# A change to a kernel

A Trainium2 kernel in raw Bass. Each change is traced through the code before it is run; then its result is given, and at the end why.

## The inputs

From the reference program:

~~~python
kernel_name = 'mk_sandwich_d1_jaxref_r4_687e42'
~~~

The reference program's inputs, by name, type and shape:

~~~text
L0_attn_x: float32 [8, 512, 256]
L0_attn_W_in: float32 [1088, 256]
L0_attn_dw_weight: float32 [512, 4]
L0_attn_dw_bias: float32 [512]
L0_attn_W_bc: float32 [4096, 512]
L0_attn_W_out: float32 [256, 512]
L0_attn_skip: float32 [512]
L0_attn_A_log: float32 [32, 32]
L0_attn_dt_bias: float32 [32]
L0_ffn_W1: float32 [1024, 256]
L0_ffn_b1: float32 [1024]
L0_ffn_W2: float32 [256, 1024]
L0_ffn_b2: float32 [256]
~~~

## The kernel

This version passes the check below. Parts that the changes do not touch are left out, as marked.

~~~python
from contextlib import ExitStack
import concourse.bass as bass
from concourse import mybir
F32 = mybir.dt.float32
ALU = mybir.AluOpType
ACT = mybir.ActivationFunctionType
AX = mybir.AxisListType
P = 128
B, T, D = 8, 512, 256
TT = T // P
KD = D // P
DI = 512
KI = DI // P
H, N, DH = 32, 32, 16
HP = P // N
HG = H // HP
NJ = 4
TAPS = 4
FF = 1024
KF = FF // P
C = 64
NC = T // C
PAIRS = NC // 2
# ... lines 24 to 29 left out
    def __init__(self, ctx, nc, name, per, step=1, credited=True):
        self.sem, self.per, self.step = ctx.enter_context(nc.semaphore(name)), per, step
        self.given = per if credited else 0
    def at(self, b, item):
        return (b * self.per + self.given + item + 1) * self.step
class Own:
    def __init__(self, sem):
        self.sem, self.n = sem, 0
    def one(self):
        self.n += 1
        return 1
# ... lines 41 to 44 left out
def project(nc, a, dram):
    with ExitStack() as ctx:
        def sb(name, shape):
            return ctx.enter_context(nc.sbuf_tensor(name, shape, F32))
        def sem(name):
            return ctx.enter_context(nc.semaphore(name))
        ident = sb("p_ident", [P, P])
        w_in = sb("w_in", [P, KD, 2 * DI + 2 * H])
# ... lines 53 to 77 left out
        ps_x = [ctx.enter_context(nc.psum_tensor(f"ps_x{k}", [P, T], F32)) for k in range(KD)]
        BANKS = 3
        ps_w = [ctx.enter_context(nc.psum_tensor(f"ps_w{k}", [P, T], F32)) for k in range(BANKS)]
        ps_l = ctx.enter_context(nc.psum_tensor("ps_l", [P, T], F32))
        ps_u = [ctx.enter_context(nc.psum_tensor(f"ps_u{k}", [P, T], F32)) for k in range(2)]
        def sig(name, per, step=1, credited=True):
            return Signal(ctx, nc, "p_" + name, per, step, credited)
# ... lines 85 to 114 left out
        with nc.Block() as block:
# ... lines 116 to 131 left out
                    sp.dma_start(dram["valT"][b], val.ap()).then_inc(val_stored.sem, val_stored.step)
# ... lines 133 to 151 left out
            def _(pe):
# ... lines 153 to 155 left out
                def transpose_xn(b):
                    pe.wait_ge(xn_ready.sem, xn_ready.at(b, TT - 1))
                    pe.wait_ge(xnT_ready.sem, xnT_ready.at(b, -1))
                    for k in range(KD):
                        for t in range(TT):
                            mm = pe.transpose(ps_x[k][:, t * P:(t + 1) * P], xn[:, t, k * P:(k + 1) * P], ident.ap())
                    mm.then_inc(xT_made.sem, xT_made.step)
                def tile(b, i):
# ... lines 164 to 170 left out
                    for k in range(KD):
                        mm = pe.matmul(ps_w[i % BANKS].ap(), w_in[:, k, col:col + P], xnT[:, k, :],
                                       start=(k == 0), stop=(k == KD - 1))
                    mm.then_inc(tile_made.sem, tile_made.step)
                def body(b, last):
                    pe.wait_ge(xnT_ready.sem, xnT_ready.at(b, KD - 1))
                    pe.wait_ge(logit_ready.sem, logit_ready.at(b, -1))
                    for k in range(KD):
                        mm = pe.matmul(ps_l[0:2 * H, :], w_in[:, k, 2 * DI:2 * DI + 2 * H], xnT[:, k, :],
# ... lines 180 to 186 left out
                    for t in range(TT):
                        pe.wait_ge(val_ready.sem, val_ready.at(b, KI - 1))
                        pe.wait_ge(u_ready.sem, u_ready.at(b, t - 2))
                        for k in range(KI):
                            mm = pe.transpose(ps_u[t % 2][:, k * P:(k + 1) * P], val[:, k, t * P:(t + 1) * P], ident.ap())
# ... lines 192 to 244 left out
            def _(dve):
# ... lines 246 to 254 left out
                def layernorm(b):
# ... lines 256 to 260 left out
                    for t in range(TT):
                        ins = dve.bn_aggr(mv[:, t, :], stats[:, t, :])
# ... lines 263 to 270 left out
                def convolve(b, taps_):
                    for k in taps_:
                        for i in range(KI):
# ... lines 274 to 279 left out
                            else:
                                ins = dve.scalar_tensor_tensor(out=conv[:, i, :], in0=src, scalar=taps[:, i, k:k + 1],
# ... lines 282 to 322 left out
                def body(b, last):
# ... lines 324 to 332 left out
                    for i in range(KI):
                        dve.wait_ge(val_ready.sem, val_ready.at(b, i))
                        dve.scalar_tensor_tensor(out=svg[:, i, :], in0=val[:, i, :], scalar=skip[:, i:i + 1],
                                                 in1=gate[:, i, :], op0=ALU.mult, op1=ALU.mult).then_inc(svg_ready.sem, svg_ready.step)
# ... lines 337 to 344 left out
def mix(nc, a, dram):
    LAST = HG - 1
    HALF = HG // 2
    SEG = NJ * HP * T // P
    STEPS = C // HALF
    with ExitStack() as ctx:
        def sb(name, shape):
            return ctx.enter_context(nc.sbuf_tensor("m_" + name, shape, F32))
        def ps(name):
            return ctx.enter_context(nc.psum_tensor("m_ps_" + name, [P, T], F32))
        def sem(name):
            return ctx.enter_context(nc.semaphore("m_" + name))
        def sig(name, per, step=1, credited=True):
            return Signal(ctx, nc, "m_" + name, per, step, credited)
        ident = sb("ident", [P, P])
        head_sum = sb("head_sum", [P, N])
        causal = sb("causal", [P, C])
        carry = sb("carry", [P, NC, C])
        A = sb("A", [P, HG])
        nA = sb("nA", [P, HG])
        one = sb("one", [P, 1])
        psi = sb("psi", [P, 2, 2, HG, NC, C + 1])
        shear = sb("shear", [P, 2, HG, T])
        prod = sb("prod", [P, 2, 2, HALF * NC])
        e_end = sb("e_end", [P, 2, HG, NC])
        w_bc = sb("w_bc", [P, NJ, KI, P])
        valT = sb("valT", [P, KI, T])
        u = sb("u", [P, 2, TT, HP * DH])
        raw = [sb(f"raw{s}", [P, NJ, T]) for s in range(2)]
        sq = sb("sq", [P, 2, T])
        scale = sb("scale", [P, NJ, T])
        rows_ = sb("rows", [P, T])
        compact = sb("compact", [P, SEG])
        factor = sb("factor", [P, SEG])
        k = [sb(f"k{s}", [P, 2, T]) for s in range(2)]
        q = [sb(f"q{s}", [P, 2, T]) for s in range(2)]
        det = [sb(f"det{s}", [P, T]) for s in range(2)]
# ... lines 382 to 387 stand in the diff
        end = sb("end", [P, 2, NC])
        coef = sb("coef", [P, 2, 2, NC])
        y = sb("y", [P, T])
        ps_a = [ps(f"a{n}") for n in range(2)]
        ps_s = ps("s")
        ps_g = ctx.enter_context(nc.psum_tensor("m_ps_g", [P, HP, T], F32))
        ps_y = ps("y")
        def ps_dX(c):
            col = PAIRS * C + c // 2 * 2 * DH
            return ps_g[:, 2 + c % 2, col:col + 2 * DH].rearrange("p (r d) -> p r d", r=2)
        consts_in = sem("consts_in")
        const_set = sem("const_set")
        w_in = [sig(f"w_in{j}", HG, 16) for j in range(NJ)]
        val_in = [sig(f"val_in{kt}", 1, 16) for kt in range(KI)]
        val_used = [sig(f"val_used{kt}", 1) for kt in range(KI - 1)]
        u_in = [sig(f"u_in{s}", HG // 2, 16) for s in range(2)]
        n_alpha_in = [sig(f"n_alpha_in{n}", HP, 16) for n in range(2)]
        beta_in = [sig(f"beta_in{n}", HP, 16) for n in range(HG)]
        e_end_in = sig("e_end_in", HP, 16)
        factor_in = sig("factor_in", 3 * HG, 16)
        beta_scaled = sig("beta_scaled", HG)
        stepped = sig("stepped", 2)
        gd_in = [sig(f"gd_in{s}", HG // 2 * HP, 16) for s in range(2)]
        log_ready = sig("log_ready", HG)
        sum_ready = sig("sum_ready", HG)
        det_ready = sig("det_ready", HG)
        a_made = sig("a_made", HG * NJ)
        raw_ready = sig("raw_ready", HG * NJ)
        sq_ready = sig("sq_ready", HG * NJ)
        sums_made = sig("sums_made", HG * NJ)
        norm_ready = sig("norm_ready", HG)
        rows_ready = sig("rows_ready", HG)
        compact_in = sig("compact_in", HG * NJ, 16)
        rows_stored = sig("rows_stored", HG, 16)
        scale_in = sig("scale_in", HG * HP, 16)
        scaled = sig("scaled", HG)
        raw_used = sig("raw_used", HG)
        k_ready = sig("k_ready", HG)
        q_ready = sig("q_ready", HG)
        g_made = sig("g_made", HG)
        g_ready = sig("g_ready", HG * 2)
# ... lines 429 to 434 stand in the diff
        X_ready = sig("X_ready", HG * (NC - 1))
        y_made = sig("y_made", HG)
        y_ready = sig("y_ready", HG)
        y_stored = sig("y_stored", HG * HP, 16)
        steps_dve, own_dve = sem("steps_dve"), sem("own_dve")
        def chunks(v):
            return v.rearrange("p (c t) -> p c t", c=NC)
        def by_chunk(v):
            return v.ap().rearrange("p r (c t) -> p r c t", c=NC)
        def over_rows_of(v):
            return chunks(v).unsqueeze(1).to_broadcast([P, 2, NC, C])
        def spread(src, parts=N):
            return src.unsqueeze(0).to_broadcast([parts, *src.shape])
        with nc.Block() as block:
            @block.sync
            def _(sp):
                for dst, name in ((ident, "ident"), (head_sum, "head_sum"), (A, "a_log")):
                    sp.dma_start(dst.ap(), a[name]).then_inc(consts_in, 16)
                for odd in range(2):
                    half = slice(odd * C, (odd + 1) * C)
                    sp.dma_start(causal[half, :], a["causal"][half, half]).then_inc(consts_in, 16)
                for s in (*w_in, *val_in, *u_in, *n_alpha_in, *beta_in, *gd_in, e_end_in, factor_in, compact_in, rows_stored,
                          scale_in):
                    sp.sem_inc(s.sem, s.given * s.step)
                def heads(name, b, h, groups):
                    return dram[name][b].rearrange("(g h) t -> h g t", h=HP)[h, groups]
                def load_u(b, group):
                    heads_of_group = slice(group * HP * DH, (group + 1) * HP * DH)
                    sp.dma_start(u[:, group % 2], dram["u"][b][:, :, heads_of_group]
                                 ).then_inc(u_in[group % 2].sem, u_in[group % 2].step)
                def load_val(b, kt):
                    sp.dma_start(valT[:, kt, :], dram["valT"][b][:, kt, :]).then_inc(val_in[kt].sem, val_in[kt].step)
                def load_n_alpha(b, half):
                    groups = slice(half * HALF, (half + 1) * HALF)
                    for h in range(HP):
                        sp.dma_start(shear[h * N:(h + 1) * N, 1, groups, :],
                                     spread(heads("n_alpha", b, h, groups))).then_inc(n_alpha_in[half].sem, n_alpha_in[half].step)
                def load_beta(b, group):
                    for h in range(HP):
                        sp.dma_start(shear[h * N:(h + 1) * N, 0, group, :],
                                                           spread(dram["beta"][b, group * HP + h])).then_inc(beta_in[group].sem, beta_in[group].step)
                def load_e_end(b):
                    for h in range(HP):
                        sp.dma_start(e_end[h * N:(h + 1) * N, 0, :, :], spread(heads("e_end", b, h, slice(0, HG)))).then_inc(e_end_in.sem, e_end_in.step)
                def load_gd(b, group):
                    d = gd_in[group % 2]
                    for h in range(HP):
                        sp.dma_start(det[group % 2][h * N:(h + 1) * N, :],
                                     spread(dram["gd"][b, group * HP + h])).then_inc(d.sem, d.step)
# ... lines 484 to 506 left out
                for j in range(NJ):
                    sp.dma_start(w_bc[:, j, :, :].rearrange("p k m -> p (k m)"), a["w_bcT"][0, j]).then_inc(w_in[j].sem, w_in[j].step)
# ... lines 509 to 522 left out
                def body(b, last):
                    for group in range(HG):
                        ahead = not (last and group == LAST)
                        if not last:
# ... lines 527 to 530 left out
                            if group == LAST - 1:
                                for kt in range(KI):
                                    if kt < KI - 1:
                                        sp.wait_ge(val_used[kt].sem, val_used[kt].at(b, 0))
                                    else:
                                        sp.wait_ge(a_made.sem, a_made.at(b, HG * NJ - 1))
                                    load_val(b + 1, kt)
                        if ahead:
# ... lines 539 to 541 left out
                            load_u(*((b, group + 1) if group < LAST else (b + 1, 0)))
                        if not (last and group >= LAST - 1):
                            two_on = (b, group + 2) if group < LAST - 1 else (b + 1, group + 2 - HG)
                            load_factor(*two_on)
                            sp.wait_ge(coef_ready.sem, coef_ready.at(b, group))
                            load_gd(*two_on)
                    if not last:
                        load_e_end(b + 1)
                over_rows(sp, body)
            @block.tensor
            def _(pe):
                for s in (a_made, *val_used, sums_made, g_made, kT_made, dX_made, y_made, even_outputs):
# ... lines 554 to 573 stand in the diff
                    pe.matmul(ps_s[j * N:(j + 1) * N, :], head_sum.ap(), sq[:, j % 2, :],
# ... lines 575 to 598 stand in the diff
                    pe.wait_ge(g_ready.sem, g_ready.at(b, group * 2 - 1))
                    for part in range(2):
                        for pair in range(PAIRS):
# ... lines 602 to 615 stand in the diff
                            mm = pe.matmul(ps_y[h * N:h * N + DH, c * C:(c + 1) * C],
                                           u[rows_of(c), s, c // 2, h * DH:(h + 1) * DH],
# ... lines 618 to 623 stand in the diff
                    pe.wait_ge(y_ready.sem, y_ready.at(b, group - 1))
# ... lines 625 to 665 stand in the diff
                own_a = sem("own_act")
                act.activation(A.ap(), A.ap(), ACT.Exp).then_inc(own_a, 1)
                act.wait_ge(own_a, 1)
                act.activation(nA.ap(), A.ap(), ACT.Copy, scale=-1.0).then_inc(own_a, 1)
                act.wait_ge(own_a, 2)
                def scale_beta(b, group):
                    act.wait_ge(beta_in[group].sem, beta_in[group].at(b, HP - 1))
                    act.activation(shear[:, 0, group, :], shear[:, 0, group, :], ACT.Copy,
                                                  scale=A[:, group:group + 1]).then_inc(beta_scaled.sem, beta_scaled.step)
                def evacuate(b, group, j, loads=True):
                    s = group % 2
                    if j == 0:
                        act.wait_ge(raw_used.sem, raw_used.at(b, group - 2))
                    act.wait_ge(a_made.sem, a_made.at(b, group * NJ + j))
                    act.wait_ge(sums_made.sem, sums_made.at(b, group * NJ + j - 2))
                    act.activation(sq[:, j % 2, :], ps_a[j % 2].ap(), ACT.Square).then_inc(sq_ready.sem, sq_ready.step)
                    act.activation(raw[s][:, j, :], ps_a[j % 2].ap(), ACT.Copy).then_inc(raw_ready.sem, raw_ready.step)
                    if loads:
                        act.dma_start(w_bc[:, j, :, :].rearrange("p k m -> p (k m)"),
                                      a["w_bcT"][(group + 1) % HG, j]).then_inc(w_in[j].sem, w_in[j].step)
                def norms(b, group):
                    act.wait_ge(sums_made.sem, sums_made.at(b, group * NJ + NJ - 1))
                    act.wait_ge(compact_in.sem, compact_in.at(b, group * NJ - 1))
                    act.activation(rows_.ap(), ps_s.ap(), ACT.Sqrt).then_inc(norm_ready.sem, norm_ready.step)
                def copy_kT(b, group):
                    for part in range(2):
# ... lines 692 to 697 stand in the diff
                    act.activation(y.ap(), ps_y.ap(), ACT.Copy).then_inc(y_ready.sem, y_ready.step)
                    act.wait_ge(y_ready.sem, y_ready.at(b, group))
                    for h in range(HP):
                        act.dma_start(dram["yT"][b, group, h * DH:(h + 1) * DH, :],
                                      y[h * N:h * N + DH, :]).then_inc(y_stored.sem, y_stored.step)
                def det_log(b, group):
                    s = group % 2
                    act.wait_ge(gd_in[s].sem, gd_in[s].at(b, (group // 2 + 1) * HP - 1))
                    act.activation(det[s].ap(), det[s].ap(), ACT.Ln, bias=one[:, :],
                                   scale=nA[:, group % HG:group % HG + 1]).then_inc(log_ready.sem, log_ready.step)
                def det_inverse(b, group):
                    act.wait_ge(sum_ready.sem, sum_ready.at(b, group))
                    act.activation(det[group % 2].ap(), det[group % 2].ap(), ACT.Exp,
                                   scale=-1.0).then_inc(det_ready.sem, det_ready.step)
                for group in range(HALF):
                    scale_beta(0, group)
                for j in range(NJ):
                    evacuate(0, 0, j)
                norms(0, 0)
                for group in range(HALF, HG):
                    scale_beta(0, group)
                det_log(0, 0)
                det_inverse(0, 0)
                for j in range(NJ):
# ... lines 722 to 752 stand in the diff
            def _(dve):
                for s in (stepped, sum_ready, rows_ready, scaled, raw_used, k_ready, q_ready, g_ready,
                          coef_ready, X_ready):
                    dve.sem_inc(s.sem, s.given * s.step)
                dve.memset(one.ap(), 1.0).then_inc(const_set, 1)
                dve.memset(e_end.ap(), 1.0).then_inc(const_set, 1)
                dve.memset(factor.ap(), 1.0).then_inc(const_set, 1)
                dve.memset(ps_y.ap(), 0.0).then_inc(const_set, 1)
                dve.memset(carry.ap(), 1.0).then_inc(const_set, 1)
                own = Own(own_dve)
                dve.wait_ge(const_set, 5)
# ... lines 764 to 771 left out
                psi_t = [psi.ap().rearrange("p r k g c t -> p r k (g c) t")[:, :, :, n * HALF * NC:(n + 1) * HALF * NC, :]
                         for n in range(2)]
                shear_t = [shear.ap().rearrange("p k g (c t) -> p k (g c) t", c=NC)[:, :, n * HALF * NC:(n + 1) * HALF * NC, :]
                           for n in range(2)]
                def start_psi(b, half):
                    dve.wait_ge(n_alpha_in[half].sem, n_alpha_in[half].at(b, HP - 1))
                    dve.wait_ge(beta_scaled.sem, beta_scaled.at(b, half * HALF + HALF - 1))
# ... lines 779 to 781 left out
                def step_psi(b, half, first, last):
                    for i in range(first, last):
# ... lines 784 to 786 left out
                        if i % 2 == 0:
                            dve.tensor_tensor(prod.ap(), psi_t[half][:, :, :, :, t],
                                              shear_t[half][:, :, :, t].unsqueeze(1).to_broadcast([P, 2, 2, HALF * NC]),
                                              ALU.mult).then_inc(steps.sem, steps.one())
                        else:
                            ins = dve.tensor_tensor(psi_t[half][:, :, :, :, t + 1], psi_t[half][:, :, :, :, t],
                                                    prod[:, :, ::-1, :], ALU.add)
                            ins.then_inc(steps.sem, steps.one()) if t < C - 1 else ins.then_inc(stepped.sem, stepped.step)
                def step_rows(b, half, t):
                    before = steps.n
                    for row in range(2):
                        if t:
                            dve.wait_ge(steps.sem, before if row else before - 1)
                        dve.tensor_tensor(prod[:, row], psi_t[half][:, row, :, :, t], shear_t[half][:, :, :, t],
                                          ALU.mult).then_inc(steps.sem, steps.one())
                    for row in range(2):
                        dve.wait_ge(steps.sem, before + 1 + row)
                        ins = dve.tensor_tensor(psi_t[half][:, row, :, :, t + 1], psi_t[half][:, row, :, :, t],
# ... lines 805 to 817 left out
                def scales(b, group, between):
# ... lines 819 to 826 left out
                    dve.tensor_tensor(compact.ap(), compact.ap(), factor.ap(), ALU.mult).then_inc(rows_ready.sem, rows_ready.step)
# ... lines 828 to 835 left out
                def body(b, last):
                    for group in range(HG):
# ... lines 838 to 841 left out
                        if last and half == 0:
                            done = end_at
                        def advance(n):
                            nonlocal done
                            n = min(n, end_at - done)
                            if n and done == 0:
                                start_psi(psi_b, half)
                            step_psi(psi_b, half, done, done + n)
                            done += n
                        dve.wait_ge(scale_in.sem, scale_in.at(b, (group + 1) * HP - 1))
                        dve.wait_ge(raw_ready.sem, raw_ready.at(b, group * NJ + 1))
                        dve.tensor_tensor(r4[:, 0:2, :], r4[:, 0:2, :], scale[:, 0:2, :], ALU.mult).then_inc(own.sem, own.one())
                        b_scaled = own.n
                        advance(1)
                        dve.wait_ge(raw_ready.sem, raw_ready.at(b, group * NJ + 3))
                        dve.tensor_tensor(r4[:, 2:4, :], r4[:, 2:4, :], scale[:, 2:4, :], ALU.mult).then_inc(scaled.sem, scaled.step)
                        advance(1)
                        dve.wait_ge(own.sem, b_scaled)
                        dve.wait_ge(kT_made.sem, kT_made.at(b, 2 * (group - 2) + 1))
                        dve.wait_ge(g_made.sem, g_made.at(b, group - 2))
                        dve.wait_ge(y_made.sem, y_made.at(b, group - 2))
                        dve.tensor_tensor(by_chunk(k[s]), over_rows_of(r4[:, 0, :]),
                                          psi[:, :, 0, group, :, 0:C], ALU.mult).then_inc(own.sem, own.one())
                        kz_made = own.n
                        advance(1)
                        dve.tensor_tensor(by_chunk(kt), over_rows_of(r4[:, 1, :]),
                                          psi[:, :, 1, group, :, 1:], ALU.mult).then_inc(own.sem, own.one())
                        kx_made = own.n
                        advance(1)
                        dve.wait_ge(scaled.sem, scaled.at(b, group))
                        dve.wait_ge(det_ready.sem, det_ready.at(b, group))
                        dve.tensor_tensor(r4[:, 2:4, :], r4[:, 2:4, :],
                                          det[s].ap().unsqueeze(1).to_broadcast([P, 2, T]), ALU.mult).then_inc(own.sem, own.one())
                        c_scaled = own.n
                        advance(1)
                        dve.wait_ge(own.sem, kx_made)
                        dve.tensor_tensor(k[s].ap(), k[s].ap(), kt.ap(), ALU.add).then_inc(k_ready.sem, k_ready.step)
                        advance(1)
                        dve.wait_ge(own.sem, c_scaled)
                        dve.wait_ge(k_ready.sem, k_ready.at(b, group))
                        dve.tensor_tensor(by_chunk(kt), over_rows_of(r4[:, 2, :]),
                                          psi[:, :, 1, group, :, 1:], ALU.mult).then_inc(own.sem, own.one())
                        advance(1)
                        dve.tensor_tensor(by_chunk(q[s])[:, ::-1], over_rows_of(r4[:, 3, :]),
                                          psi[:, :, 0, group, :, 1:], ALU.mult).then_inc(raw_used.sem, raw_used.step)
                        cz_made = own.n
                        advance(1)
                        dve.wait_ge(own.sem, cz_made)
                        dve.wait_ge(raw_used.sem, raw_used.at(b, group))
                        dve.tensor_tensor(q[s][:, 0, :], kt[:, 1, :], q[s][:, 0, :], ALU.subtract).then_inc(own.sem, own.one())
                        advance(1)
                        dve.tensor_tensor(q[s][:, 1, :], q[s][:, 1, :], kt[:, 0, :], ALU.subtract).then_inc(q_ready.sem, q_ready.step)
                        advance(1)
                        det_end = chunks(det[s].ap())[:, :, C - 1]
                        dve.wait_ge(e_end_in.sem, e_end_in.at(b, HP - 1))
                        dve.tensor_tensor(end.ap(), det_end.unsqueeze(1).to_broadcast([P, 2, NC]), e_end[:, :, group, :],
                                          ALU.mult).then_inc(own.sem, own.one())
                        end_made = own.n
                        advance(1)
                        dve.wait_ge(own.sem, end_made)
                        dve.tensor_tensor(coef.ap(), psi[:, ::-1, ::-1, group, :, C].rearrange("p r k c -> p k r c"),
                                          end.ap().unsqueeze(2).to_broadcast([P, 2, 2, NC]),
                                          ALU.mult).then_inc(coef_ready.sem, coef_ready.step)
                        advance(1)
# ... lines 906 to 929 stand in the diff
                            advance(1)
                            dve.wait_ge(own.sem, cross_made)
                            flat = cross.ap().rearrange("p o i d -> p (o i) d")
# ... lines 933 to 938 stand in the diff
                    clear_counts()
                over_rows(dve, body)
def ffn(nc, a, dram, out):
    F32R = mybir.dt.float32r
    with ExitStack() as ctx:
        def sb(name, shape, dt=F32):
            return ctx.enter_context(nc.sbuf_tensor("f_" + name, shape, dt))
        def sem(name):
            return ctx.enter_context(nc.semaphore("f_" + name))
        def sig(name, per, step=1, credited=True):
            return Signal(ctx, nc, "f_" + name, per, step, credited)
# ... lines 950 to 983 left out
        ps_o = [ctx.enter_context(nc.psum_tensor(f"f_ps_o{k}", [P, 2, D], F32)) for k in range(2)]
        ps_x = [ctx.enter_context(nc.psum_tensor(f"f_ps_x{k}", [P, T], F32)) for k in range(KD)]
        ps_h = [ctx.enter_context(nc.psum_tensor(f"f_ps_h{k}", [P, T], F32)) for k in range(2)]
        ps_2 = [ctx.enter_context(nc.psum_tensor(f"f_ps_2{k}", [P, 2, D], F32)) for k in range(2)]
# ... lines 988 to 1008 left out
        g_ready = sig("g_ready", KF)
# ... lines 1010 to 1024 left out
        with nc.Block() as block:
# ... lines 1026 to 1070 left out
            def _(pe):
# ... lines 1072 to 1074 left out
                def project_out(b, s, t):
# ... lines 1076 to 1078 left out
                    for k in range(KI):
                        mm = pe.matmul(ps_o[t // 2][:, t % 2, :], y[s][:, k, t * P:(t + 1) * P], w_out[:, k, :],
# ... lines 1081 to 1083 left out
                def transpose_xn(b):
                    pe.wait_ge(xn_ready.sem, xn_ready.at(b, 0))
                    pe.wait_ge(xl_ready.sem, xl_ready.at(b, -1))
                    for k in range(KD):
                        for t in range(TT):
                            mm = pe.transpose(ps_x[k][:, t * P:(t + 1) * P], xn[:, t, k * P:(k + 1) * P], ident.ap())
# ... lines 1090 to 1099 left out
                def body(b, s, i, left):
                    pe.wait_ge(xl_ready.sem, xl_ready.at(b, KD - 1))
                    for f in range(KF):
                        pe.wait_ge(g_ready.sem, g_ready.at(b, f - 2))
                        for k in range(KD):
                            for part in (xh, xl):
                                mm = pe.matmul(ps_h[f % 2].ap(), t1[:, k, f * P:(f + 1) * P], part[:, k, :],
# ... lines 1107 to 1115 left out
                    for t in range(TT):
                        for f in range(KF):
                            for part in (gh, gl):
                                mm = pe.matmul(ps_2[t // 2][:, t % 2, :], part[:, f, t * P:(t + 1) * P], t2[:, f, :],
                                               start=(f == 0 and part is gh), stop=(f == KF - 1 and part is gl),
                                               skip_group_check=True)
# ... lines 1122 to 1175 left out
            def _(dve):
# ... lines 1177 to 1181 left out
                def moments(src, n, signal):
# ... lines 1183 to 1185 left out
                    for t in range(TT):
                        ins = dve.bn_aggr(mv[n][:, t, :], stats[:, t, :])
                        ins.then_inc(own.sem, own.one()) if t < TT - 1 else ins.then_inc(signal.sem, signal.step)
                def normalise(dst, src, n, count=None):
                    for t in range(TT):
                        ins = dve.tensor_scalar(dst[:, t, :], src(t), mv[n][:, t, 0:1], rstd[n][:, t:t + 1],
# ... lines 1192 to 1245 left out
                def body(b, s, i, left):
# ... lines 1247 to 1259 left out
                    for half_ in range(2):
                        ins = dve.tensor_tensor(o2[:, 2 * half_:2 * half_ + 2, :], ps_2[half_].ap(),
# ... lines 1262 to 1291 left out
def kernel(L0_attn_x, L0_attn_W_in, L0_attn_dw_weight, L0_attn_dw_bias, L0_attn_W_bc, L0_attn_W_out, L0_attn_skip,
# ... lines 1293 to 1299 left out
    w_in = np.asarray(L0_attn_W_in)
    steps = w_in[2 * DI:].reshape(H, 2, D)
    w_bc = np.asarray(L0_attn_W_bc).reshape(HG, HP, NJ, N, KI, P)
# ... lines 1303 to 1326 left out
~~~

## The check

Each version is built for the chip and then run in the instruction-level simulator with its race detector on. The run must end, and the outputs must be finite and agree with the reference within bounds. A version can fail by a data race, a semaphore race, a deadlock, NaN or inf, wrong values, a read of memory that it has not written, or a refusal by the build. The simulator fills memory that was never written with NaN and refuses most reads of bytes that still belong to an earlier tile.

## Change 1, to the kernel above

~~~diff
--- before.py
+++ after.py
@@ -382,6 +382,7 @@
         kt = sb("kt", [P, 2, T])
         g = sb("g", [P, HP, PAIRS * C])
         kT = sb("kT", [P, 2, T])
+        dX = sb("dX", [P, NC - 1, 2, DH])
         X = sb("X", [P, NC - 1, 2, DH])
         cross = sb("cross", [P, 2, 2, DH])
         V = sb("V", [P, 2, DH])
@@ -429,6 +430,7 @@
         kT_made = sig("kT_made", HG * 2)
         kT_ready = sig("kT_ready", HG * 2)
         dX_made = sig("dX_made", HG)
+        dX_ready = sig("dX_ready", HG)
         passed, sp_passed = sem("passed"), sem("sp_passed")
         even_outputs = sig("even_outputs", HG)
         coef_ready = sig("coef_ready", HG)
@@ -554,20 +556,19 @@
                     pe.sem_inc(s.sem, s.given * s.step)
                 pe.wait_ge(consts_in, 80)
                 pe.wait_ge(const_set, 5)
-                def products(b, group, js):
-                    for j in js:
-                        pe.wait_ge(w_in[j].sem, w_in[j].at(b, group))
-                        pe.wait_ge(raw_ready.sem, raw_ready.at(b, group * NJ + j - 2))
-                        for kt in range(KI):
-                            if group % HG == 0 and j == 0:
-                                pe.wait_ge(val_in[kt].sem, val_in[kt].at(b, group // HG))
-                            mm = pe.matmul(ps_a[j % 2].ap(), w_bc[:, j, kt, :], valT[:, kt, :],
-                                           start=(kt == 0), stop=(kt == KI - 1))
-                            if group % HG == LAST and j == NJ - 1 and kt < KI - 1:
-                                mm.then_inc(val_used[kt].sem, val_used[kt].step)
-                        mm.then_inc(a_made.sem, a_made.step)
-                        if j:
-                            sum_squares(b, group, j - 1)
+                def product(b, group, j, parts):
+                    for kt in parts:
+                        if kt == 0:
+                            pe.wait_ge(w_in[j].sem, w_in[j].at(b, group))
+                            pe.wait_ge(raw_ready.sem, raw_ready.at(b, group * NJ + j - 2))
+                        if group % HG == 0 and j == 0:
+                            pe.wait_ge(val_in[kt].sem, val_in[kt].at(b, group // HG))
+                        mm = pe.matmul(ps_a[j % 2].ap(), w_bc[:, j, kt, :], valT[:, kt, :],
+                                       start=(kt == 0), stop=(kt == KI - 1), skip_group_check=True)
+                        if kt == KI - 1:
+                            mm.then_inc(a_made.sem, a_made.step)
+                        elif group % HG == LAST and j == NJ - 1:
+                            mm.then_inc(val_used[kt].sem, val_used[kt].step)
                 def sum_squares(b, group, j):
                     pe.wait_ge(sq_ready.sem, sq_ready.at(b, group * NJ + j))
                     pe.wait_ge(norm_ready.sem, norm_ready.at(b, group - 1))
@@ -575,24 +576,24 @@
                               start=True, stop=True, skip_group_check=True).then_inc(sums_made.sem, sums_made.step)
                 def rows_of(c):
                     return slice(c % 2 * C, (c % 2 + 1) * C)
-                def scores(s):
-                    for c in range(NC):
-                        cols, into = slice(c * C, (c + 1) * C), slice(c // 2 * C, (c // 2 + 1) * C)
-                        for part in range(2):
-                            for h in range(HP):
-                                heads = slice(h * N, (h + 1) * N)
-                                mm = pe.matmul(ps_g[rows_of(c), h, into], k[s][heads, part, cols], q[s][heads, part, cols],
-                                               start=(part == 0), stop=(part == 1), skip_group_check=True)
-                    mm.then_inc(g_made.sem, g_made.step)
-                def chunk_states(s):
-                    for c in range(NC - 1):
-                        for part in range(2):
-                            for h in range(HP):
-                                heads = slice(c // 2 * P + h * N, c // 2 * P + (h + 1) * N)
-                                mm = pe.matmul(ps_dX(c)[h * N:(h + 1) * N, part, :], kT[rows_of(c), part, heads],
-                                               u[rows_of(c), s, c // 2, h * DH:(h + 1) * DH], start=True, stop=True,
-                                               skip_group_check=True)
-                    return mm
+                def scores(s, c):
+                    cols, into = slice(c * C, (c + 1) * C), slice(c // 2 * C, (c // 2 + 1) * C)
+                    for part in range(2):
+                        for h in range(HP):
+                            heads = slice(h * N, (h + 1) * N)
+                            mm = pe.matmul(ps_g[rows_of(c), h, into], k[s][heads, part, cols], q[s][heads, part, cols],
+                                           start=(part == 0), stop=(part == 1), skip_group_check=True)
+                    if c == NC - 1:
+                        mm.then_inc(g_made.sem, g_made.step)
+                def chunk_states(s, c):
+                    for part in range(2):
+                        for h in range(HP):
+                            heads = slice(c // 2 * P + h * N, c // 2 * P + (h + 1) * N)
+                            mm = pe.matmul(ps_dX(c)[h * N:(h + 1) * N, part, :], kT[rows_of(c), part, heads],
+                                           u[rows_of(c), s, c // 2, h * DH:(h + 1) * DH], start=True, stop=True,
+                                           skip_group_check=True)
+                    if c == NC - 2:
+                        mm.then_inc(dX_made.sem, dX_made.step)
                 def transpose_k(b, group):
                     s = group % 2
                     pe.wait_ge(k_ready.sem, k_ready.at(b, group))
@@ -602,14 +603,29 @@
                             mm = pe.transpose(ps_g[:, part, pair * P:(pair + 1) * P],
                                               k[s][:, part, pair * P:(pair + 1) * P], ident.ap())
                         mm.then_inc(kT_made.sem, kT_made.step)
-                def inner(b, group):
+                def inner(b, group, ahead):
                     s = group % 2
+                    if ahead:
+                        product(b, group + 2, 0, (0, 1))
                     pe.wait_ge(kT_ready.sem, kT_ready.at(b, group * 2 + 1))
                     pe.wait_ge(u_in[s].sem, u_in[s].at(b, group // 2))
                     pe.sem_inc(passed, 1)
-                    chunk_states(s).then_inc(dX_made.sem, dX_made.step)
+                    for c in range(NC - 1):
+                        if ahead and c == NC // 2:
+                            product(b, group + 2, 0, (2,))
+                        chunk_states(s, c)
+                    if ahead:
+                        product(b, group + 2, 0, (3,))
+                    pe.wait_ge(dX_ready.sem, dX_ready.at(b, group))
                     pe.wait_ge(q_ready.sem, q_ready.at(b, group))
-                    scores(s)
+                    for c in range(NC):
+                        scores(s, c)
+                        if ahead and c % 2:
+                            product(b, group + 2, 1, (c // 2,))
+                    if ahead:
+                        sum_squares(b, group + 2, 0)
+                        product(b, group + 2, 2, range(KI))
+                        sum_squares(b, group + 2, 1)
                 def inner_outputs(s, odd):
                     for c in range(odd, NC, 2):
                         for h in range(HP):
@@ -618,6 +634,14 @@
                                            g[rows_of(c), h, c // 2 * C:(c // 2 + 1) * C],
                                            start=(c == 0), stop=True, skip_group_check=True)
                     return mm
+                def outer_outputs(s, c):
+                    cols = slice(c * C, (c + 1) * C)
+                    for part in range(2):
+                        for h in range(HP):
+                            heads = slice(h * N, (h + 1) * N)
+                            pe.matmul(ps_y[h * N:h * N + DH, cols], X[heads, c - 1, part, :],
+                                      q[s][heads, part, cols], start=False, stop=(part == 1),
+                                      skip_group_check=True)
                 def outputs(b, group, more):
                     s = group % 2
                     pe.wait_ge(g_ready.sem, g_ready.at(b, group * 2 + 1))
@@ -625,41 +649,39 @@
                     pe.sem_inc(passed, 1)
                     inner_outputs(s, 0).then_inc(even_outputs.sem, even_outputs.step)
                     if more:
-                        sum_squares(b, group + 2, NJ - 1)
+                        product(b, group + 2, 3, (0,))
                     pe.wait_ge(X_ready.sem, X_ready.at(b, (group + 1) * (NC - 1) - 1))
                     pe.sem_inc(passed, 1)
                     for c in range(1, NC):
-                        cols = slice(c * C, (c + 1) * C)
-                        for part in range(2):
-                            for h in range(HP):
-                                heads = slice(h * N, (h + 1) * N)
-                                mm = pe.matmul(ps_y[h * N:h * N + DH, cols], X[heads, c - 1, part, :],
-                                               q[s][heads, part, cols], start=False, stop=(part == 1),
-                                               skip_group_check=True)
+                        outer_outputs(s, c)
+                        if more and c in (2, 4, 6):
+                            product(b, group + 2, 3, (c // 2,))
+                    if more:
+                        sum_squares(b, group + 2, 2)
                     pe.wait_ge(even_outputs.sem, even_outputs.at(b, group))
                     pe.sem_inc(passed, 1)
                     inner_outputs(s, 1).then_inc(y_made.sem, y_made.step)
+                    if more:
+                        sum_squares(b, group + 2, 3)
                 for group in range(2):
-                    products(0, group, range(NJ))
+                    for j in range(NJ):
+                        product(0, group, j, range(KI))
+                        if j:
+                            sum_squares(0, group, j - 1)
                     sum_squares(0, group, NJ - 1)
                 transpose_k(0, 0)
-                products(0, 2, (0,))
-                inner(0, 0)
+                inner(0, 0, True)
                 def body(b, last):
                     for group in range(HG):
-                        if not (last and group >= LAST - 1):
-                            products(b, group + 2, range(1, NJ))
                         outputs(b, group, not (last and group >= LAST - 1))
                         if not (last and group == LAST):
                             transpose_k(b, group + 1)
-                            if not (last and group >= LAST - 2):
-                                products(b, group + 3, (0,))
-                            inner(b, group + 1)
+                            inner(b, group + 1, not (last and group >= LAST - 2))
                 over_rows(pe, body)
             @block.scalar
             def _(act):
-                for s in (beta_scaled, log_ready, det_ready, raw_ready, sq_ready, norm_ready, kT_ready, y_ready,
-                          y_stored):
+                for s in (beta_scaled, log_ready, det_ready, raw_ready, sq_ready, norm_ready, kT_ready, dX_ready,
+                          y_ready, y_stored):
                     act.sem_inc(s.sem, s.given * s.step)
                 act.wait_ge(consts_in, 80)
                 act.wait_ge(const_set, 5)
@@ -692,6 +714,15 @@
                         act.wait_ge(kT_made.sem, kT_made.at(b, group * 2 + part))
                         act.wait_ge(dX_made.sem, dX_made.at(b, group - 1))
                         act.activation(kT[:, part, :], ps_g[:, part, :], ACT.Copy).then_inc(kT_ready.sem, kT_ready.step)
+                def copy_dX(b, group):
+                    act.wait_ge(dX_made.sem, dX_made.at(b, group))
+                    act.wait_ge(X_ready.sem, X_ready.at(b, group * (NC - 1) - 1))
+                    for odd in range(2):
+                        count = NC // 2 - odd
+                        ins = act.activation(dX[:, odd:NC - 1:2].rearrange("p c r d -> p c (r d)"),
+                                             ps_g[:, 2 + odd, PAIRS * C:PAIRS * C + count * 2 * DH
+                                                  ].rearrange("p (c e) -> p c e", c=count), ACT.Copy)
+                    ins.then_inc(dX_ready.sem, dX_ready.step)
                 def store_y(b, group):
                     act.wait_ge(y_made.sem, y_made.at(b, group))
                     act.wait_ge(y_stored.sem, y_stored.at(b, group * HP - 1))
@@ -722,31 +753,37 @@
                     evacuate(0, 1, j)
                 norms(0, 1)
                 copy_kT(0, 0)
+                copy_dX(0, 0)
                 evacuate(0, 2, 0)
                 det_log(0, 1)
+                evacuate(0, 2, 1)
+                evacuate(0, 2, 2)
+                det_inverse(0, 1)
                 def body(b, last):
                     for group in range(HG):
                         unit = group + 1
                         more = not (last and group >= LAST - 1)
                         here = not (last and group == LAST)
-                        loads = not (last and group == LAST - 2)
+                        ahead = not (last and group >= LAST - 2)
                         if more:
-                            evacuate(b, group + 2, 1, loads)
-                            evacuate(b, group + 2, 2, loads)
-                        if not last:
-                            scale_beta(b + 1, group)
-                        if here:
-                            det_inverse(b, unit)
-                        if more:
-                            evacuate(b, group + 2, 3, loads)
+                            evacuate(b, group + 2, 3, not (last and group == LAST - 2))
                             norms(b, group + 2)
                         if here:
                             copy_kT(b, unit)
                         store_y(b, group)
-                        if not (last and group >= LAST - 2):
+                        if here:
+                            copy_dX(b, unit)
+                        if ahead:
                             evacuate(b, group + 3, 0, not (last and group == LAST - 3))
                         if more:
                             det_log(b, group + 2)
+                        if not last:
+                            scale_beta(b + 1, group)
+                        if ahead:
+                            evacuate(b, group + 3, 1, not (last and group == LAST - 3))
+                            evacuate(b, group + 3, 2, not (last and group == LAST - 3))
+                        if more:
+                            det_inverse(b, group + 2)
                 over_rows(act, body)
                 act.wait_ge(y_stored.sem, y_stored.at(B - 1, HG * HP - 1))
             @block.vector
@@ -906,24 +943,16 @@
                         if not (last and group == LAST):
                             scales(b, group + 1, advance)
                         dve.wait_ge(y_made.sem, y_made.at(b, group - 1))
-                        for two in range(2):
-                            heads = slice(two * 2, two * 2 + 2)
-                            dve.wait_ge(g_made.sem, g_made.at(b, group))
-                            dve.tensor_tensor(g[:, heads, :].rearrange("p h (c t) -> p h c t", c=PAIRS),
-                                              ps_g[:, heads, 0:PAIRS * C].rearrange("p h (c t) -> p h c t", c=PAIRS),
-                                              causal.ap().unsqueeze(1).unsqueeze(1).to_broadcast([P, 2, PAIRS, C]),
-                                              ALU.mult).then_inc(g_ready.sem, g_ready.step)
-                            advance(1)
-                        dve.wait_ge(dX_made.sem, dX_made.at(b, group))
+                        dve.wait_ge(dX_ready.sem, dX_ready.at(b, group))
                         dve.wait_ge(coef_ready.sem, coef_ready.at(b, group))
                         dve.wait_ge(y_made.sem, y_made.at(b, group - 1))
                         for c in range(NC - 1):
                             if c:
-                                dve.tensor_tensor(V.ap(), ps_dX(c), X[:, c - 1], ALU.add).then_inc(own.sem, own.one())
+                                dve.tensor_tensor(V.ap(), dX[:, c], X[:, c - 1], ALU.add).then_inc(own.sem, own.one())
                                 v_made = own.n
                                 advance(1)
                                 dve.wait_ge(own.sem, v_made)
-                            into = V.ap() if c else ps_dX(0)
+                            into = V.ap() if c else dX[:, 0]
                             dve.tensor_tensor(cross.ap(), coef[:, :, :, c].unsqueeze(3).to_broadcast([P, 2, 2, DH]),
                                               into.unsqueeze(1).to_broadcast([P, 2, 2, DH]), ALU.mult).then_inc(own.sem, own.one())
                             cross_made = own.n
@@ -933,6 +962,14 @@
                             dve.tensor_tensor(X[:, c], flat[:, 0:4:3], flat[:, 1:3], ALU.subtract).then_inc(X_ready.sem, X_ready.step)
                             advance(1)
                             dve.wait_ge(X_ready.sem, X_ready.at(b, group * (NC - 1) + c))
+                        for two in range(2):
+                            heads = slice(two * 2, two * 2 + 2)
+                            dve.wait_ge(g_made.sem, g_made.at(b, group))
+                            dve.tensor_tensor(g[:, heads, :].rearrange("p h (c t) -> p h c t", c=PAIRS),
+                                              ps_g[:, heads, 0:PAIRS * C].rearrange("p h (c t) -> p h c t", c=PAIRS),
+                                              causal.ap().unsqueeze(1).unsqueeze(1).to_broadcast([P, 2, PAIRS, C]),
+                                              ALU.mult).then_inc(g_ready.sem, g_ready.step)
+                            advance(1)
                         if not (last and group == LAST):
                             log_sum(b, group + 1)
                         advance(end_at - done)
~~~

### Trace

1. Hunks in order.
   - SBUF `dX` [P, 7, 2, 16] is added (224 fp32, 896 bytes per partition), with signal `dX_ready`, one per group.
   - PE: `products` becomes `product(b, group, j, parts)`, which touches `ps_a[j % 2]`, `w_in`, `val_in`, `raw_ready`, `a_made` and `val_used`.
   - PE: `scores` and `chunk_states` take one chunk and increment at c = 7 and c = 6.
   - PE: `inner` interleaves the products of group+2 (j = 0, 1, 2) and waits on `dX_ready`.
   - PE: `outputs` interleaves j = 3. The prologue and body calls follow.
   - ACT: `copy_dX` is new. The order of `evacuate`, `scale_beta`, `det_log` and `det_inverse` in the body changes.
   - DVE: the X chain reads `dX` instead of PSUM and moves ahead of the masking that makes `g`.

2. Shapes of `copy_dX`. For odd = 0, count = 4 and `dX[:, 0:7:2]` holds chunks 0, 2, 4, 6. For odd = 1, count = 3 and it holds chunks 1, 3, 5. The source is bank 2 + odd, columns 256 to 256 + count*32. `ps_dX(c)` uses bank 2 + c % 2 and column 256 + c // 2 * 32, so each chunk matches. ACT may read PSUM and write SBUF. Each element of `dX` is written before `dX_ready`, whose increment sits on the second activation; the Trainium skill gives ScalarE a strict FIFO queue. The DVE read waits `dX_ready.at(b, group)`.

3. Is `dX` overwritten too early? `copy_dX` waits `X_ready.at(b, group * (NC - 1) - 1)`, the last X of the group before. That subtract follows waits on `v_made` and `cross_made`, which cover the readers of `dX`. Closed.

4. Bank conflicts on `ps_g`. ACT reads banks 2 and 3 after `dX_made`. PE's next writes there are `scores`, behind `pe.wait_ge(dX_ready...)`. DVE reads `ps_g` after `g_made`. PE's next transposes wait `g_ready.at(b, group * 2 - 1)`, which covers both halves. The products placed between write `ps_a`, a separate tensor of one full bank. Closed.

5. Interleaved accumulation. `first_mm` clears a bank by quadrant. The j = 1 product in `ps_a[1]` has start at kt = 0 and later parts 1, 2, 3 at c = 3, 5, 7. `scores` touches only `ps_g`, and `sum_squares` only `ps_s`. For j = 3 the parts are 0, then 1, 2, 3 at c = 2, 4, 6, beside `ps_y`. No other start touches `ps_a[1]` in between. The bits survive.

6. `product` waits. Part 0 waits `raw_ready` at item group*4 + j - 2. For (2, 0) that is item 6, given by `evacuate(0, 1, 2)`. For (2, 3) it is item 9, given by `evacuate(0, 2, 1)` in the new prologue. The last part increments `a_made`, and on group 7, j = 3, parts 0 to 2 increment `val_used`, as before.

7. First trip over PE, ACT and DVE. PE: `transpose_k(0, 0)`, two parts of (2, 0), wait for kT, chunk states, part 3, `a_made` item 8, then wait for `dX_ready`. ACT: `copy_kT(0, 0)`, `copy_dX(0, 0)`, `evacuate(0, 2, 0)`, which waits `raw_used.at(0, 0)`. DVE gives that in body(0, 0) without needing any of these. PE then does scores, (2, 1), `sum_squares` 0, (2, 2), `sum_squares` 1. ACT follows with `evacuate(0, 2, 1)` and `(0, 2, 2)`. `det_inverse(0, 1)` waits `sum_ready`, which DVE gives at the end of body(0, 0) after X and g, needing `dX_ready` and `g_made`. Both were given. No cycle here.

8. Middle trip, on `det_inverse`. In body(b, group) ACT ends with `det_inverse(b, group + 2)`, waiting for the end of DVE body(group + 1). DVE needs there `dX_ready(group + 1)`, `g_made(group + 1)`, `y_made(group)` and the norms of group + 2. In ACT's order `norms(b, group + 2)`, `copy_kT`, `store_y` and `copy_dX(b, group + 1)` all come earlier. PE reaches `inner(group + 1)` with the evacuations of group + 2 that ACT issues first. That loop closes cleanly.

9. `scale_beta` moved. Before, it stood ahead of `evacuate(b, group + 3, 0)`. Now it stands after it. Which waits lie between? `evacuate` with j = 0 begins with `act.wait_ge(raw_used.sem, raw_used.at(b, group - 2))`. Called with group + 3, it needs `raw_used` of group + 1. With b = 0, group = 3: ACT issues `evacuate(0, 6, 0)`, which waits for `raw_used(0, 4)`, and only later `scale_beta(1, 3)`.

10. Does DVE need `scale_beta(1, 3)` before `raw_used(0, 4)`? `start_psi(b, half)` waits `beta_scaled.at(b, half * HALF + HALF - 1)`; for row 1, half 0, that is item 3 of row 1, the one `scale_beta(1, 3)` gives. `advance` calls `start_psi(psi_b, half)` when `done == 0`. The lines that set `half`, `psi_b` and `end_at` (838 to 841) are left out. What is printed bounds them. `if last and half == 0: done = end_at` shows that half 0 is prepared for the next row. Psi of half 0 is read by groups 0 to 3 of this row, up to `coef` in body(b, 3), so it cannot restart before then. It must be ready for body(b + 1, 0). `STEPS = C // HALF` spreads the 64 time steps over four groups, hence groups 4 to 7.

11. So in DVE body(0, 4) the first `advance(1)`, straight after the multiply of `r4[:, 0:2, :]`, calls `start_psi(1, 0)` and waits for `beta_scaled` item 3 of row 1. The increment of `raw_used` for group 4 is on the `by_chunk(q[s])` multiply, several `advance` calls later on the same in-order engine. The cycle: DVE waits for `scale_beta(1, 3)`. ACT holds that behind `evacuate(0, 6, 0)`, which waits for `raw_used(0, 4)`, which DVE has not reached.

12. Can the initial credit break it? `Signal.at` adds `given` to every target, so credits satisfy only negative items of row 0; item 4 needs a real increment. Does the prologue scale early? It scales only row 0 (`scale_beta(0, group)`). Same shape at the row end: body(b, 7) of ACT waits `raw_used(b + 1, 0)` in `evacuate(b, 10, 0)` before `scale_beta(b + 1, 7)`, and `start_psi(b + 1, 1)` needs that item. In the old order `scale_beta(b + 1, 3)` depended on nothing of DVE body(4).

13. Remaining places. The masking still has `y_made(group - 1)` before it. `X` overwrites wait for the same. The end tests `ahead` in ACT (`group >= LAST - 2`) match PE's argument to `inner`, and `more` matches too, so counts balance.

14. The data accesses close. The ordering of `scale_beta` after `evacuate(b, group + 3, 0)` gives a circular wait between ACT and DVE at row 0, group 3 against 4, on every schedule. The one dependence on unseen lines is the group at which half 0 restarts, and the printed lines fix it at 4. The forecast is a deadlock.

Verdict before the run: it deadlocks (chance of passing: 7 in 100).

### Result

The version deadlocked.

~~~text
DeadlockException: Deadlock detected!
simulate(): machine quiescent with 5 timeline(s) still parked — deadlock:
  Core 0: ACT waits for PE, PE waits for DVE, DVE waits for ACT.
  The program has branches, so an instruction said to be still to come may never run.
  Core 0: ACT is stuck at I-6482 (EventSemaphore, just before kernel.py:716): m_kT_made (Sem177) is 24 and must be >= 25. PE I-1993 (Matmult, kernel.py:603) adds 1 on each pass of its loop, and PE is stuck in that loop at I-2845; 29 more instructions would add to it.
  Core 0: PE is stuck at I-2845 (EventSemaphore, just before kernel.py:603): m_k_ready (Sem173) is 12 and must be >= 13. DVE I-7789 (TensorTensor, kernel.py:915) adds 1 on each pass of its loop, and DVE is stuck in that loop at I-12462; 15 more instructions would add to it.
  Core 0: DVE is stuck at I-12462 (FusedRegOps, just before kernel.py:825): m_beta_scaled (Sem155) is 19 and must be >= 20. ACT I-6278 (Activation, kernel.py:695) adds 1 on each pass of its loop, and ACT is stuck in that loop at I-6482; 7 more instructions would add to it.
  Core 0: PL is stuck at I-10154 (EventSemaphore): barrier_Pool_Activation_PE_DVE_SP_gather (Sem96) is 0 and must be >= 4. ACT I-10145 (Drain, just after kernel.py:732) would add 1, but comes 453 instructions after I-6482, where ACT is stuck; 7 more instructions would add to it.
  ... the rest is left out
~~~

## Trying a fix

Step 11 found it. DVE's line, `m_beta_scaled` 19 against 20, is the next row's item 3; ACT's line, `m_kT_made` 24 against 25, shows ACT already held at `copy_kT` for group 4, before step 11's `evacuate`; PE's line, `m_k_ready` 12 against 13, joins them.

~~~diff
--- before.py
+++ after.py
@@ -766,4 +766,6 @@
                         here = not (last and group == LAST)
                         ahead = not (last and group >= LAST - 2)
+                        if not last:
+                            scale_beta(b + 1, group)
                         if more:
                             evacuate(b, group + 2, 3, not (last and group == LAST - 2))
@@ -778,6 +780,4 @@
                         if more:
                             det_log(b, group + 2)
-                        if not last:
-                            scale_beta(b + 1, group)
                         if ahead:
                             evacuate(b, group + 3, 1, not (last and group == LAST - 3))
~~~

`scale_beta(b + 1, 3)` now precedes `copy_kT` of group 4, and item 7 at the row end precedes its group likewise. The preceding `det_inverse` waits for `sum_ready` of group + 1, so DVE is nearly through body(group) and the beta load likely needs nothing later from ACT. No count or space changes. A race or a row-end fault hidden behind the deadlock remains the main risk. Chance of passing: 84 in 100.

The patched version passed the check.

The run confirms that `scale_beta` at the head of ACT's body ends the deadlock and that no second fault shows; the patched version was not run on a chip. It cures the fault, since the starved increment no longer stands behind `copy_kT`. It gives up the later place that the change gave this call, behind `copy_dX` and `det_log`. The same move covers the row end, which no run tested alone. The forecast's "likely needs nothing later from ACT" is a guess at left-out load lines.

## Why change 1 failed

The deciding rule comes from the code: an increment must not stand behind a wait that depends on it, in one engine's order. Before the change, the `scale_beta` call of group 3 stood ahead of `copy_kT(0, 4)`, so nothing from DVE's group 4 was needed to reach it. A chip would hang too: the waits are real semaphore waits, and the Trainium skill's page on debugging hangs names an unsatisfiable set of waits as a cause.

The trace in hindsight. Steps 9 to 11 decided it, with the right starved wait and the right late increment but not the wait at which ACT stopped. Step 9, "Which waits lie between?", answers only `evacuate(0, 6, 0)`; `copy_kT(0, 4)`, `store_y(0, 3)` and `copy_dX(0, 4)` also lie between and come first. Step 11's "ACT holds that behind `evacuate(0, 6, 0)`", misses the first wait: ACT stopped earlier, at `copy_kT(0, 4)`, and PE is in the ring. Step 8, "That loop closes cleanly", fails for group 3, where that copy is not passed. Step 10 inferred, without the left-out lines 838 to 841, that half 0 restarts in group 4; the run's counts agree with it. Step 14 repeats that edge with its "circular wait between ACT and DVE", and leaves PE out. Step 12 takes the same edge at the row end, where `copy_kT(b, 8)` comes before `evacuate(b, 10, 0)`. The row-end case was never reached in the failing version, and the patched version no longer has that order.

To carry over. When a call that feeds another engine is moved later in an in-order body, list every wait it now stands behind, in order, and follow each through third engines to the consumer. Try the group where the consumer first needs the next row's item.
